# A change to a kernel

A Trainium2 kernel in raw Bass. Each change is traced through the code before it is run; then its result is given, and at the end why.

## The inputs

From the reference program:

~~~python
kernel_name = 'mk_flamingo_gated_d1_seqx_r4_5b9086'
~~~

The reference program's inputs, by name, type and shape:

~~~text
x: float32 [4, 512, 256]
ctx_1024: float32 [4, 512, 256]
g_xattn: float32 [1]
g_ffn: float32 [1]
L0_xattn_Wq: float32 [256, 256]
L0_xattn_bq: float32 [256]
L0_xattn_Wk: float32 [256, 256]
L0_xattn_bk: float32 [256]
L0_xattn_Wv: float32 [256, 256]
L0_xattn_bv: float32 [256]
L0_xattn_Wo: float32 [256, 256]
L0_xattn_bo: float32 [256]
L0_ffn_q_node_w: float32 [15, 256]
L0_ffn_q_node_b: float32 [15]
L0_ffn_q_w1: float32 [16, 256, 64]
L0_ffn_q_b1: float32 [16, 64]
L0_ffn_q_w2: float32 [16, 64, 256]
L0_ffn_q_b2: float32 [16, 256]
L0_ffn_k_node_w: float32 [15, 256]
L0_ffn_k_node_b: float32 [15]
L0_ffn_k_w1: float32 [16, 256, 64]
L0_ffn_k_b1: float32 [16, 64]
L0_ffn_k_w2: float32 [16, 64, 256]
L0_ffn_k_b2: float32 [16, 256]
L0_ffn_v_node_w: float32 [15, 256]
L0_ffn_v_node_b: float32 [15]
L0_ffn_v_w1: float32 [16, 256, 64]
L0_ffn_v_b1: float32 [16, 64]
L0_ffn_v_w2: float32 [16, 64, 256]
L0_ffn_v_b2: float32 [16, 256]
~~~

## The kernel

This version passes the check below. Parts that the changes do not touch are left out, as marked.

~~~python
import concourse.bass as bass
from concourse import mybir
from contextlib import ExitStack
F32 = mybir.dt.float32
BF16 = mybir.dt.bfloat16
I32 = mybir.dt.int32
ALU = mybir.AluOpType
ACT = mybir.ActivationFunctionType
AX = mybir.AxisListType
P = 128
B, S, D = 4, 512, 256
H, HD = 16, 16
TB = S // P
T = B * TB
KT = D // P
HG = 4
NG = H // HG
STRIP = 32
VW = HD + 1
VROW = H * VW + STRIP - VW
# ... lines 21 to 31 stand in the diff
MASKED = -1e30
Q_PARTS = [0, 0, 0, 1, 1, 2]
K_PARTS = [0, 1, 2, 0, 1, 0]
ROWS = HD * len(Q_PARTS)
ROWS_MAX = ROWS + 3
WIDTH = [S - P * j for j in range(TB)]
START = [sum(WIDTH[:j]) for j in range(TB)]
SEEN = sum(WIDTH)
MAX_UNITS = [(0, [0, 1, 2, 3]), (1, [0, 1]), (1, [2, 3])] + [(i, [h]) for i in (2, 3) for h in range(HG)]
EXP_UNITS = [(j, [h]) for j in (0, 1) for h in range(HG)] + [(2, [0, 1]), (2, [2, 3]), (3, [0, 1, 2, 3])]
NU = len(MAX_UNITS)
# ... lines 43 to 51 stand in the diff
def build(nc, x, ctxt, g_x, g_f, wq, bq, wk, bk, wv, bv, wo, bo, trees, out):
    xr = x.rearrange("b (t p) d -> b p t d", p=P)
# ... lines 54 to 60 stand in the diff
        def sb(name, shape, dt=F32):
            return stack.enter_context(nc.sbuf_tensor(name, shape, dt))
        def pb(name, shape, dt=F32):
            return stack.enter_context(nc.psum_tensor(name, shape, dt))
        def sem(name):
            return stack.enter_context(nc.semaphore(name))
        X = sb("X", [P, T, D])
        XS = sb("XS", [P, T, D])
        XT = sb("XT", [P, KT, S])
# ... lines 70 to 76 left out
        Q32 = sb("Q32", [P, 4, S])
        PARTS = sb("PARTS", [P, 4, 3, S], BF16)
        QK = sb("QK", [P, 2, 2, H * S], BF16)
        VA = sb("VA", [P, 2, TB, VROW])
        PT = sb("PT", [P, 2, HG, SEEN])
        AT = sb("AT", [P, NG, S])
        OT = sb("OT", [P, 2, S])
        ident = sb("ident", [P, P])
        identb = sb("identb", [P, P], BF16)
# ... lines 86 to 88 left out
        onesb = sb("onesb", [P, P], BF16)
        iota_row = sb("iota_row", [P, P])
# ... lines 91 to 96 left out
        tg = sb("tg", [P, 2])
        stats = sb("stats", [P, T, 6])
# ... lines 99 to 102 left out
        MX = sb("MX", [P, 2, NG, TB, HG])
# ... lines 104 to 106 left out
        SC = sb("SC", [P, T, SETS * NODES])
        POSI = sb("POSI", [P, T * SETS], I32)
        LEAFI = MX[:, :, :, :, :].rearrange("p n g t h -> p (n g t h)").bitcast(I32)[:, 0:NT]
        CX = [XS[:, TB * (B - 1):TB * B, :]] * (B - 1) + [Q32[:, 0:2, :].rearrange("p c (t d) -> p (c t) d", d=D)]
        pt0 = PT[:, 0, :, :].rearrange("p h s -> p (h s)")
        pt1 = PT[:, 1, :, :].rearrange("p h s -> p (h s)")
# ... lines 113 to 117 left out
        W1 = QK[:, 0, :, :].rearrange("p a n -> p (a n)").bitcast(F32)[:, 0:SETS * LEAVES * 2 * HID]
        W2 = [QK[:, 1, 0, :].bitcast(F32), QK[:, 1, 1, :].bitcast(F32), pt0[:, 0:LEAVES * D]]
        used = [0]
        def carve(region, cols, dt=F32):
            words = cols * (2 if dt == BF16 else 4) // 4
            used[0] += words
            part = region[:, used[0] - words:used[0]]
            return part if dt == F32 else part.bitcast(dt)
        vaf = VA[:, :, :, :].rearrange("p a t c -> p (a t c)")
        atf = AT[:, :, :].rearrange("p g s -> p (g s)")
# ... lines 128 to 155 stand in the diff
        def y_rows(s, t):
            return (YQ[t // (T // 2)][:, t % (T // 2), :], XS[:, t, :], YV[:, t, :])[s]
        YT = [XT, CT]
        PR = Q32[:, 0:2, :]
        PRT = Q32[:, 2:4, :]
# ... lines 161 to 164 left out
        ps_exp = pb("ps_exp", [P, EXP_BANKS, 512])
        ps_max = pb("ps_max", [P, MAX_BANKS, 512])
        ps_pv = pb("ps_pv", [P, 512])
        ps_a = pb("ps_a", [P, 512])
        ps_d = pb("ps_d", [P, 512])
# ... lines 170 to 173 left out
        x_in = [sem(f"x_in{b}") for b in range(B)]
        c_in = [sem(f"c_in{b}") for b in range(B)]
        w_in = [sem(f"w_in{n}") for n in range(4)]
        small_in = sem("small_in")
        bias_in = sem("bias_in")
        node_in = sem("node_in")
        consts = sem("consts")
        ones_in = sem("ones_in")
        bob_ready = sem("bob_ready")
        xb_ready = sem("xb_ready")
        tanh_done = sem("tanh_done")
        bias_done = sem("bias_done")
        a_full, a_free = sem("a_full"), sem("a_free")
        d_full, d_free = sem("d_full"), sem("d_free")
        xn_ready = sem("xn_ready")
        chain_dve, chain_act, chain_pool = sem("chain_dve"), sem("chain_act"), sem("chain_pool")
        parts_ready = sem("parts_ready")
        parts_out = [sem(f"parts_out{n}") for n in range(2)]
        qk_in = [sem(f"qk_in{n}") for n in range(2)]
        max_full, max_free = sem("max_full"), sem("max_free")
        mp_ready = sem("mp_ready")
        mt_in = [sem(f"mt_in{n}") for n in range(2)]
        exp_full, exp_free = sem("exp_full"), sem("exp_free")
        pv_done = sem("pv_done")
# ... lines 198 to 208 stand in the diff
        y_out = [sem(f"y_out{n}") for n in range(YSR)]
        u_in = [[sem(f"u_in{s}{b}") for b in range(B)] for s in range(SETS)]
        ta_full, ta_free, td_full, td_free = (sem(n) for n in ("ta_full", "ta_free", "td_full", "td_free"))
        s_full, s_max, s_exp, p_full, p_free, o_full, out_ready = (
            sem(n) for n in ("s_full", "s_max", "s_exp", "p_full", "p_free", "o_full", "out_ready"))
# ... lines 214 to 220 stand in the diff
                ("d", ("node", 0)), ("a", ("b1", 0))]
        uses += front(0, ["xt", "ct", "q", "k", "v"]) + front(1, ["xt", "ct", "q", "k", "v"]) + [("a", ("m", 0))]
        for b in range(B):
            ahead = b + 2 if b + 2 < B else None
            if ahead:
                uses += front(ahead, ["xt"])
            uses += [("a", ("m", NG * b + 1))]
            if ahead:
# ... lines 229 to 243 left out
        turn = {}
# ... lines 245 to 247 left out
        emptied = dict(a=a_free, d=d_free)
        filled = dict(a=a_full, d=d_full)
        bank_of = {what: bank for bank, what in uses}
        scratch = dict(a=ps_a, d=ps_d)
        def claim(pe, what):
            if turn[what]:
                pe.wait_ge(emptied[bank_of[what]], turn[what])
            return scratch[bank_of[what]]
# ... lines 256 to 261 stand in the diff
        block = stack.enter_context(nc.Block())
        @block.sync
        def _(sp):
            sp.dma_start(X[:, 0:TB, :], xr[0]).then_inc(x_in[0], 16)
            sp.dma_start(CX[0], cr[0]).then_inc(c_in[0], 16)
            for n, w in enumerate((wq, wk, wv, wo)):
                sp.dma_start(RAW[n], w.rearrange("(a p) d -> p a d", p=P)).then_inc(w_in[n], 16)
            sp.dma_start(X[:, TB:2 * TB, :], xr[1]).then_inc(x_in[1], 16)
            sp.dma_start(X[:, 2 * TB:3 * TB, :], xr[2]).then_inc(x_in[2], 16)
            sp.dma_start(X[:, 3 * TB:4 * TB, :], xr[3]).then_inc(x_in[3], 16)
            sp.wait_ge(consts, 3)
# ... lines 273 to 276 left out
            def bounce_out(b):
                for c in range(4):
                    sp.wait_ge(parts_ready, 4 * b + c + 1)
                    sp.dma_start(parts_dram[b, c // 2, :, P * (c % 2):P * (c % 2 + 1), :].rearrange("n p s -> p n s"),
                                 PARTS[:, c, :, :]).then_inc(parts_out[c // 2], 16)
            def bounce_in(b):
                if b >= 2:
                    sp.wait_ge(exp_full, NU * NG * (b - 1))
                for s, used in enumerate((Q_PARTS, K_PARTS)):
                    sp.wait_ge(parts_out[s], 32 * (b + 1))
# ... lines 287 to 289 left out
            def load_ctx(b):
                sp.wait_ge(a_full, turn["ct", b - 1, 0] + 1)
                sp.wait_ge(d_full, turn["ct", b - 1, 1] + 1)
                if b == B - 1:
                    sp.wait_ge(parts_ready, 4 * b)
                sp.dma_start(CX[b], cr[b]).then_inc(c_in[b], 16)
            load_ctx(1)
            bounce_out(0)
            bounce_in(0)
# ... lines 299 to 309 stand in the diff
                if b + 3 < B:
                    load_ctx(b + 3)
                if b + 2 < B:
                    bounce_in(b + 2)
                if b == B - 2:
                    sp.wait_ge(exp_full, NU * NG * (B - 1))
                    for s in range(SETS):
                        sp.dma_start(W1[:, LEAVES * 2 * HID * s:LEAVES * 2 * HID * (s + 1)].rearrange("p (l n) -> p l n", l=LEAVES),
                                     trees[s][2].rearrange("l (p j) h -> p l (j h)", j=2)).then_inc(w1_in, 16)
            for s in range(SETS):
                if s == 0:
                    sp.wait_ge(exp_full, NU * NG * B)
                if s == 2:
                    sp.wait_ge(pv_done, TB * NG * B)
                sp.dma_start(W2[s][0:HID, :].rearrange("p (l d) -> p l d", l=LEAVES),
# ... lines 325 to 338 stand in the diff
                    sp.wait_ge(y_free, r + 1)
                    sp.dma_start(ys_dram[r // PAIRS][rows(r), :].rearrange("(k p) d -> p k d", p=P),
                                 YS[:, r % YSR, 0:n, :]).then_inc(y_out[r % YSR], 16)
            for n in range(T):
                sp.wait_ge(out_ready, n + 1)
                sp.dma_start(outr[n // TB, :, n % TB, :], X[:, n, :]).then_inc(out_done, 16)
            sp.wait_ge(out_done, 16 * T)
        @block.gpsimd
        def _(pool):
            links = 0
            def link(ins):
                nonlocal links
                links += 1
                ins.then_inc(chain_pool, 1)
                pool.wait_ge(chain_pool, links)
            made = 0
            def const(ins):
                nonlocal made
                made += 1
                ins.then_inc(consts, 1)
# ... lines 359 to 378 left out
            def split(b):
                for c in range(4):
                    bank, what = ("a", "d")[c % 2], (("q", "k")[c // 2], b, c % 2)
                    pool.wait_ge(emptied[bank], turn[what] + 1)
                    link(nc.gpsimd.tensor_tensor(Q32[:, c, :], Q32[:, c, :], PARTS[:, c, 0, :], ALU.subtract))
                    link(nc.gpsimd.tensor_copy(PARTS[:, c, 1, :], Q32[:, c, :]))
                    nc.gpsimd.tensor_tensor(PARTS[:, c, 2, :], Q32[:, c, :], PARTS[:, c, 1, :],
                                            ALU.subtract).then_inc(parts_ready, 1)
                    pool.wait_ge(parts_ready, 4 * b + c + 1)
# ... lines 388 to 391 left out
            nc.gpsimd.tensor_scalar(bob[:, :], bob[:, :], tg[:, 0:1], None, ALU.mult).then_inc(bob_ready, 1)
            pool.wait_ge(bob_ready, 1)
            for b in range(B):
                pool.wait_ge(xn_ready, XN1_TURN(b))
                xb = X[:, TB * b:TB * (b + 1), :]
                nc.gpsimd.tensor_tensor(xb, xb, bob[:, :].unsqueeze(1).to_broadcast([P, TB, D]), ALU.add).then_inc(xb_ready, 1)
# ... lines 398 to 414 stand in the diff
                    c = t * SETS + s
                    if s < SETS - 1:
# ... lines 417 to 423 stand in the diff
            with nc.allow_non_contiguous_dma(reason="three vectors of 256 elements"):
                act.dma_start(bias[:, 0, :], bq.rearrange("(a p) -> p a", p=P)).then_inc(bias_in, 16)
                act.dma_start(bias[:, 1, :], bk.rearrange("(a p) -> p a", p=P)).then_inc(bias_in, 16)
            def small(dst, src):
                act.dma_start(dst, src).then_inc(small_in, 16)
            small(gates[:, 0:1], g_x.to_broadcast([P, 1]))
            small(gates[:, 1:2], g_f.to_broadcast([P, 1]))
            small(bvb[:, :], bv.rearrange("(a d) -> a d", a=1).to_broadcast([P, D]))
            for s in range(SETS):
                small(nbb[:, NODES * s:NODES * (s + 1)],
                      trees[s][1].rearrange("(a d) -> a d", a=1).to_broadcast([P, NODES]))
                act.dma_start(RAWN[NODES * s:NODES * (s + 1), :], trees[s][0]).then_inc(node_in, 16)
# ... lines 436 to 439 left out
            def evac(what, dst, src, func=ACT.Copy, **kw):
                act.wait_ge(a_full, turn[what] + 1)
                nc.scalar.activation(dst, src, func, **kw).then_inc(a_free, 1)
            wide = ps_a[:, :].rearrange("p (a s) -> p a s", a=KT)
# ... lines 444 to 447 left out
            nc.scalar.activation(tg[:, :], gates[:, :], ACT.Tanh).then_inc(tanh_done, 1)
            def evac_parts(what, c, s):
                act.wait_ge(a_full, turn[what] + 1)
# ... lines 451 to 494 left out
            for b in range(B):
                for hg in range(NG):
# ... lines 497 to 499 left out
                    for u, (j, heads) in enumerate(EXP_UNITS):
# ... lines 501 to 503 left out
                        nc.scalar.activation(
                            PT[:, grp % 2, heads[0]:heads[-1] + 1, START[j]:START[j] + w],
                            ps_exp[:, k % EXP_BANKS, 0:w * len(heads)].rearrange("p (h s) -> p h s", h=len(heads)),
                            ACT.Exp).then_inc(exp_free, 1)
# ... lines 508 to 517 left out
                        if b + 2 < B:
                            if NU * hg + u == XT_AT + 2:
                                evac_xt(b + 2)
                            if NU * hg + u == CT_AT + 2:
                                evac_ct(b + 2)
                            if NU * hg + u == Q_AT + 2:
                                evac_q(b + 2)
                            if NU * hg + u == K_AT + 2:
# ... lines 526 to 543 stand in the diff
                    act.wait_ge(h_full, r + 1)
                    if r >= 2:
                        act.wait_ge(y_full, r - 1)
                    for k, j in enumerate(slots(r)):
                        half = slice(HID * k, HID * (k + 1))
                        last = nc.scalar.activation(HT[0:HID, r % 2, k, :], ps_max[half, r % 2, 0:P], ACT.Relu,
                                                    bias=B1T[half, bass.ds(leaf[k] + LEAVES * (j // SLOTS), 1)])
                    last.then_inc(ht_free, 1)
            for n in range(T + 1):
                b = n // TB
                if n < T and n % TB == 0:
                    if b:
                        act.wait_ge(s_full, TB * b)
                    for s in range(2):
                        act.wait_ge(ta_full, 2 * b + s + 1)
                        nc.scalar.activation(YT[s][:, 0, :], ps_exp[:, 0, :], ACT.Copy).then_inc(ta_free, 1)
                if n < T:
# ... lines 561 to 563 left out
                    nc.scalar.activation(PR[:, n % 2, :], ps_max[:, n % 2, :], ACT.Exp, bias=negm[:, n % 2:n % 2 + 1],
                                         scale=D ** -0.5, accum_out=esum[:, n % 2:n % 2 + 1]).then_inc(s_exp, 1)
# ... lines 566 to 572 left out
        def _(pe):
            pe.wait_ge(consts, 2)
            def transposes(what, srcs, idn=ident, dt=F32):
                ps = claim(pe, what)
                ps = ps[:, :] if dt == F32 else ps[:, :].bitcast(dt)
                at = 0
# ... lines 579 to 597 left out
            def project(b, nm, wt, src, what):
                for m in range(KT):
                    ps = claim(pe, (nm, b, m))
# ... lines 601 to 611 left out
            def project_v(b):
                for u in range(2):
                    ps = claim(pe, ("v", b, u))
# ... lines 615 to 624 left out
            def max_unit(b, n):
# ... lines 626 to 632 left out
                ps = ps_max[:, k % MAX_BANKS, 0:w * len(heads)].rearrange("p (h s) -> p h s", h=len(heads))
# ... lines 634 to 661 left out
            def pv(b, hg, j):
                grp = NG * b + hg
                if hg == 0 and j == 0:
                    pe.wait_ge(d_free, turn["v", b, 1] + 1)
# ... lines 666 to 668 left out
                pe.wait_ge(exp_free, NU * grp + last + 1)
# ... lines 670 to 675 left out
            def minus_max(grp):
                pe.wait_ge(mp_ready, grp + 1)
                transposes(("m", grp), [MP[:, grp % 2, t, :, :].rearrange("p n h -> p (n h)") for t in range(TB)], identb,
                           BF16)
            def by_token(b, hg):
# ... lines 681 to 689 stand in the diff
                        pe.wait_ge(a_free, turn["aot", b, 0] + 1)
                        pe.wait_ge(d_free, turn["aot", b, 1] + 1)
                    for t in range(2):
                        for k in range(KT):
# ... lines 694 to 700 stand in the diff
                    transposes(("x2t", b, k), [XS[:, TB * b + t, P * k:P * (k + 1)] for t in range(TB)])
            def node_scores_pe(b):
                ps = claim(pe, ("n", b, 0))
                pe.wait_ge(a_free, turn["x2t", b, 0] + 1)
                pe.wait_ge(d_free, turn["x2t", b, 1] + 1)
                w = SETS * NODES
                for t in range(TB):
                    for k in range(KT):
                        last = nc.tensor.matmul(ps[:, w * t:w * (t + 1)], XT[:, k, P * t:P * (t + 1)], NODET[:, k, :],
                                                start=(k == 0), stop=(k == KT - 1))
                last.then_inc(d_full, 1)
# ... lines 712 to 721 left out
            for b in range(B):
# ... lines 723 to 727 left out
                for n in range(NU * NG + PV_LAG):
# ... lines 729 to 749 left out
                    if b and n == X2T_AT:
                        second_norm_pe(b - 1)
                    if b and n == NODE_AT:
                        node_scores_pe(b - 1)
                by_token(b, NG - 1)
# ... lines 755 to 787 stand in the diff
                                     start=True, stop=True)
# ... lines 789 to 802 stand in the diff
                if 0 <= r < NP:
                    for s in range(SETS):
                        if SLOTS * s in slots(r):
# ... lines 806 to 809 left out
                    for k, j in enumerate(slots(r)):
# ... lines 811 to 859 left out
        def _(dve):
            links = 0
            def link(ins):
                nonlocal links
                links += 1
                ins.then_inc(chain_dve, 1)
                dve.wait_ge(chain_dve, links)
# ... lines 867 to 894 left out
            def second_norm(b, step):
                if step < LN_STEPS:
                    row_stats(TB * b, TB * (b + 1), step)
                elif step < LN_STEPS + TB:
                    ins = normed(TB * b + step - LN_STEPS)
# ... lines 900 to 908 left out
            def evac(what, fn):
                dve.wait_ge(d_full, turn[what] + 1)
                fn().then_inc(d_free, 1)
            def copy(dst, src):
                return lambda: nc.vector.tensor_copy(dst, src)
            wide = ps_d[:, :].rearrange("p (a s) -> p a s", a=KT)
# ... lines 915 to 949 left out
            def split_max(grp):
                b, hg = divmod(grp, NG)
                dve.wait_ge(max_free, NU * (grp + 1))
                if grp >= 2:
                    dve.wait_ge(a_full, turn["m", grp - 2] + 1)
# ... lines 955 to 959 left out
                nc.vector.tensor_tensor(m[2], MR[:, 1], m[1], ALU.subtract).then_inc(mp_ready, 1)
# ... lines 961 to 965 left out
            def normalise(b, hg):
                if hg == 0 and b:
                    dve.wait_ge(a_full, turn["aot", b - 1, 0] + 1)
                    dve.wait_ge(d_full, turn["aot", b - 1, 1] + 1)
                dve.wait_ge(d_full, turn["t", b, hg] + 1)
                o = ps_d[:, :].rearrange("p (n c) -> p n c", c=STRIP)
                link(nc.vector.reciprocal(rden[:, :], o[:, :, HD]))
                nc.vector.tensor_tensor(
                    AO[:, :, HG * HD * hg:HG * HD * (hg + 1)].rearrange("p t (h c) -> p t h c", c=HD),
                    o[:, :, 0:HD].rearrange("p (t h) c -> p t h c", h=HG),
                    rden[:, :].rearrange("p (t h) -> p t h", h=HG).unsqueeze(3).to_broadcast([P, TB, HG, HD]),
                    ALU.mult).then_inc(d_free, 1)
# ... lines 978 to 990 stand in the diff
                for t in range(TB):
                    last = nc.vector.tensor_tensor(SC[:, TB * b + t, :], ps_d[:, w * t:w * (t + 1)], nbb[:, :], ALU.add)
                last.then_inc(d_free, 1)
            dve.wait_ge(x_in[0], 16)
            for step in range(LN_STEPS):
                row_stats(0, TB, step)
            norm_in(0)
            dve.wait_ge(bias_in, 32)
            nc.vector.tensor_scalar(bias[:, 0, :], bias[:, 0, :], QSCALE[0], None, ALU.mult).then_inc(bias_done, 1)
# ... lines 1000 to 1011 left out
            for step in range(LN_STEPS):
                row_stats(TB, T, step)
# ... lines 1014 to 1016 left out
            evac_q(1)
            evac_k(1)
# ... lines 1019 to 1024 stand in the diff
                for k in range(NU * NG + PV_LAG):
                    if k < NU * NG:
                        maxima(NU * NG * b + k + LEAD)
                    if k > NU and k % NU == PV_LAG + 3:
                        normalise(b, k // NU - 1)
# ... lines 1030 to 1038 left out
                    if b:
                        if LN_AT <= k:
                            second_norm(b - 1, k - LN_AT)
                        if k == X2T_AT + 2:
# ... lines 1043 to 1122 stand in the diff
                        dve.wait_ge(y_out[r % YSR], 16 * (r // YSR))
                    nc.vector.tensor_copy(YS[:, r % YSR, 0:n, :].rearrange("p k d -> p (k d)"),
                                          ps_y(r)[:, 0:n * D]).then_inc(y_free, 1)
            for n in range(T + 2):
                b = n // TB
                if n < T and n % TB == 0:
                    if b:
                        dve.wait_ge(s_full, TB * b)
                    for s in range(2):
                        dve.wait_ge(td_full, 2 * b + s + 1)
                        nc.vector.tensor_copy(YT[s][:, 1, :], ps_exp[:, 1, :]).then_inc(td_free, 1)
                if n < T:
                    dve.wait_ge(s_full, n + 1)
                    link(nc.vector.tensor_reduce(m2[:, n % 2:n % 2 + 1], ps_max[:, n % 2, :], AX.X, ALU.max))
                    nc.vector.tensor_scalar(negm[:, n % 2:n % 2 + 1], m2[:, n % 2:n % 2 + 1], -(D ** -0.5), None,
                                            ALU.mult).then_inc(s_max, 1)
# ... lines 1139 to 1155 left out
def kernel(**inputs):
# ... lines 1157 to 1162 left out
    for name in _INS:
        a = _np.ascontiguousarray(inputs[name])
        arrays[f"in_{name}_dram"] = a
        args.append(nc.dram_tensor(f"in_{name}_dram", a.shape, _mybir.dt.from_np(a.dtype), kind="ExternalInput").ap())
# ... lines 1167 to 1171 left out
~~~

## The check

Each version is built for the chip and then run in the instruction-level simulator with its race detector on. The run must end, and the outputs must be finite and agree with the reference within bounds. A version can fail by a data race, a semaphore race, a deadlock, NaN or inf, wrong values, a read of memory that it has not written, or a refusal by the build. The simulator fills memory that was never written with NaN and refuses most reads of bytes that still belong to an earlier tile.

## Change 1, to the kernel above

~~~diff
--- before.py
+++ after.py
@@ -21,11 +21,11 @@
 LEAVES, HID, DEPTH = 16, 64, 4
 NODES = LEAVES - 1
 SETS = 3
-SLOTS = B * S // P + LEAVES - 1
+SLOTS = T + LEAVES - 1
 NT = SETS * SLOTS
 PAIRS = (SLOTS + 1) // 2
 NP = SETS * PAIRS
-FILLS = -(-SLOTS * P // (B * S))
+LOADS = T // 2
 GXR = 4
 YSR = 4
 EPS = 1e-5
@@ -43,9 +43,11 @@
 assert NU == len(EXP_UNITS)
 MAX_BANKS, EXP_BANKS = 2, 3
 PV_LAG = 3
+LOAD_LEAD = 3
 WARM = {0: 10, 1: 6}
 LEAD = 18
-LN_STEPS = 21
+LN_STEPS = 17
+ROUTE_STEPS = 9
 LN_AT, X2T_AT, NODE_AT = 1, 31, 35
 XT_AT, CT_AT, Q_AT, K_AT = 2, 9, 13, 21
 MINUS_AT = [13 - LEAD + 11 * n for n in range(1, 5)]
@@ -54,7 +56,7 @@
     cr = ctxt.rearrange("b (t p) d -> b p t d", p=P)
     outr = out.rearrange("b (t p) d -> b p t d", p=P)
     parts_dram = nc.dram_tensor("parts_dram", (B, 2, 3, D, S), BF16, kind="Internal").ap()
-    xs_dram = [nc.dram_tensor(f"xs_dram{s}", (SLOTS * P, D), F32, kind="Internal").ap() for s in range(SETS)]
+    xs_dram = [nc.dram_tensor(f"xs_dram{s}", (B * S, D), F32, kind="Internal").ap() for s in range(SETS)]
     ys_dram = [nc.dram_tensor(f"ys_dram{s}", (SLOTS * P, D), F32, kind="Internal").ap() for s in range(SETS)]
     stack = ExitStack()
     with stack:
@@ -128,28 +130,33 @@
         def va(n, t):
             return VA[:, n, t, 0:H * VW].rearrange("p (h c) -> p h c", c=VW)
         TS = T * SETS
-        GO = carve(vaf, TS * NODES + 0, BF16).rearrange("p (n k) -> p n k", k=NODES)
-        LV = [carve(vaf, TS * 2 ** d, BF16).rearrange("p (n k) -> p n k", k=2 ** d) for d in (1, 2, 3, 4)]
+        q32f = Q32[:, :, :].rearrange("p c s -> p (c s)")
+        GO = carve(q32f, TS * NODES, BF16).rearrange("p (n k) -> p n k", k=NODES)
+        LV = [carve(q32f, TS * 2 ** d, BF16).rearrange("p (n k) -> p n k", k=2 ** d) for d in (1, 2, 3, 4)]
+        CUM = carve(q32f, TS * LEAVES, BF16)
+        used[0] = 0
         ONE16 = carve(vaf, LEAVES)
         TOT = carve(vaf, SETS * LEAVES)
         CEND = carve(vaf, SETS * LEAVES)
         BEG = carve(vaf, SETS * LEAVES)
         POSF = carve(vaf, TS)
-        TOTI = carve(vaf, SETS * LEAVES, I32)
+        ENDS = carve(vaf, SETS * LEAVES)
+        LEAFOF = carve(vaf, TS)
         LEAFF = carve(vaf, SETS * SLOTS)
         assert used[0] <= vaf.shape[1] and SLOTS % 2
         used[0] = 0
-        CUM = [carve(atf, TS * LEAVES, BF16) for _ in range(2)]
         RK = carve(atf, TS * LEAVES)
-        LEQ = Q32[:, 2:4, :].rearrange("p t d -> p (t d)")[:, 0:TS * SLOTS // 2].bitcast(BF16)
         used[0] = 0
-        GX = carve(pt1, GXR * 2 * D).rearrange("p (n k d) -> p n k d", n=GXR, k=2)
-        GXT = carve(pt1, 2 * 2 * D).rearrange("p (n k a c) -> p n k a c", n=2, k=2, a=2)
+        GX = Q32[:, :, :].rearrange("p c s -> p (c s)").rearrange("p (n k d) -> p n k d", n=GXR, k=2)
+        GXS = XT[:, :, :].rearrange("p k s -> p (k s)").rearrange("p (n k a c) -> p n k a c", n=2, k=2, a=2)
+        GXT = carve(pt1, T * D)
         W1S = carve(pt1, 2 * 2 * 2 * HID).rearrange("p (n k d) -> p n k d", n=2, k=2)
         HT = carve(pt1, 2 * 2 * P).rearrange("p (n k d) -> p n k d", n=2, k=2)
         assert used[0] <= pt1.shape[1]
         used[0] = 0
         partsf = PARTS[:, :, :, :].rearrange("p c n s -> p (c n s)").bitcast(F32)
+        LEQ = carve(partsf, SETS * SLOTS * LEAVES, BF16)
+        POSY = carve(partsf, TS, I32)
         YS = carve(partsf, YSR * 2 * D).rearrange("p (n k d) -> p n k d", n=YSR, k=2)
         YQ = [region[:, 0:T // 2 * D].rearrange("p (t d) -> p t d", d=D) for region in (vaf, atf)]
         YV = QK[:, 1, 0, :].bitcast(F32).rearrange("p (t d) -> p t d", t=T)
@@ -198,11 +205,10 @@
         ot_ready = sem("ot_ready")
         out_done = sem("out_done")
         xs_out = [sem(f"xs_out{s}") for s in range(SETS)]
-        filled_in = sem("filled_in")
         w1_in = sem("w1_in")
         w2_in = [sem(f"w2_in{n}") for n in range(SETS)]
-        sel_ready, rank_full, pos_ready, leaf_ready = (
-            sem(n) for n in ("sel_ready", "rank_full", "pos_ready", "leaf_ready"))
+        sel_ready, rank_full, pos_ready, leaf_ready, pos_y_ready = (
+            sem(n) for n in ("sel_ready", "rank_full", "pos_ready", "leaf_ready", "pos_y_ready"))
         gx_in = [sem(f"gx_in{n}") for n in range(GXR)]
         xt_full, xt_free, h_full, w1_ready, ht_free, y_full, y_free = (
             sem(n) for n in ("xt_full", "xt_free", "h_full", "w1_ready", "ht_free", "y_full", "y_free"))
@@ -214,7 +220,7 @@
         def front(b, names):
             return [(bank, (name, b, m)) for name in names for m, bank in enumerate("dd" if name == "v" else "ad")]
         def back(b):
-            return [("a", ("aot", b, 0)), ("d", ("aot", b, 1)), ("d", ("o", b, 0)), ("d", ("o", b, 1))]
+            return [("a", ("aot", b, 0)), ("d", ("aot", b, 1)), ("d", ("o", b, 0)), ("a", ("o", b, 1))]
         def scores(b):
             return [("a", ("x2t", b, 0)), ("d", ("x2t", b, 1)), ("d", ("n", b, 0))]
         uses = [("a", ("w", 0)), ("d", ("w", 1)), ("a", ("w", 2)), ("d", ("w", 3)),
@@ -256,6 +262,13 @@
         def slots(p):
             first = SLOTS * (p // PAIRS) + 2 * (p % PAIRS)
             return [first] if p % PAIRS == PAIRS - 1 else [first, first + 1]
+        def turned_at(u):
+            s, n = divmod(u, LOADS)
+            return n if s == 0 else PAIRS * (s - 1) + LOADS + 5 + n
+        turns = {turned_at(u): u for u in range(SETS * LOADS)}
+        loads = {}
+        for u in range(SETS * LOADS):
+            loads.setdefault(max(0, turned_at(u) - LOAD_LEAD), []).append(u)
         def rows(p):
             first = 2 * P * (p % PAIRS)
             return slice(first, first + P * len(slots(p)))
@@ -299,11 +312,6 @@
             bounce_out(1)
             load_ctx(2)
             bounce_in(1)
-            for s in range(SETS):
-                for n in range(FILLS):
-                    lo, hi = B * S * n, min(B * S * (n + 1), SLOTS * P)
-                    sp.dma_start(xs_dram[s][lo:hi, :], x.rearrange("b s d -> (b s) d")[0:hi - lo, :]
-                                 ).then_inc(filled_in, 16)
             for b in range(B):
                 if b + 2 < B:
                     bounce_out(b + 2)
@@ -325,14 +333,16 @@
                              trees[s][4].rearrange("l h d -> h l d")).then_inc(w2_in[s], 16)
                 sp.dma_start(W2[s][HID:HID + 1, :], trees[s][5].rearrange("(a l) d -> a (l d)", a=1)).then_inc(w2_in[s], 16)
             for i in range(NP + GXR + 1):
-                if i < NP:
-                    n = len(slots(i))
-                    sp.wait_ge(xs_out[i // PAIRS], 16 * T)
-                    if i >= GXR:
-                        sp.wait_ge(xt_full, i - GXR + 1)
-                    sp.dma_start(GX[:, i % GXR, 0:n, :],
-                                 xs_dram[i // PAIRS][rows(i), :].rearrange("(k p) d -> p k d", p=P)
-                                 ).then_inc(gx_in[i % GXR], 16)
+                for u in loads.get(i, []):
+                    s, n = divmod(u, LOADS)
+                    if u == 0:
+                        sp.wait_ge(pos_y_ready, 1)
+                    sp.wait_ge(xs_out[s], 16 * T)
+                    if u >= GXR:
+                        sp.wait_ge(xt_full, u - GXR + 1)
+                    sp.dma_start(GX[:, u % GXR, :, :],
+                                 xs_dram[s][2 * P * n:2 * P * (n + 1), :].rearrange("(k p) d -> p k d", p=P)
+                                 ).then_inc(gx_in[u % GXR], 16)
                 r = i - GXR - 1
                 if r >= 0:
                     n = len(slots(r))
@@ -398,17 +408,20 @@
                 if b + 2 < B:
                     split(b + 2)
             pool.wait_ge(xn_ready, XN2_TURN(B - 1))
-            pool.wait_ge(filled_in, 16 * FILLS * SETS)
-            pool.wait_ge(pos_ready, 1)
             for s in range(SETS):
+                pool.wait_ge(pos_ready, 1 if s == 0 else 2)
                 for t in range(T):
                     c = t * SETS + s
                     if s:
-                        pool.wait_ge(xt_full, PAIRS * (s - 1) + 1 + 2 * t // 3)
+                        ahead = t // 2 - 2 if s == 1 else 10 + 3 * t // 4
+                        if ahead > 0:
+                            pool.wait_ge(h_full, ahead)
                     nc.gpsimd.indirect_dma_start(
                         out=xs_dram[s][:, :], out_offset=bass.IndirectOffsetOnAxis(ap=POSI[:, c:c + 1], axis=0),
                         in_=XS[:, t, :], in_offset=None).then_inc(xs_out[s], 16)
             for s in range(SETS):
+                if s == 0:
+                    pool.wait_ge(pos_y_ready, 1)
                 for n in range(YSR):
                     pool.wait_ge(y_out[n], 16 * len(range(n, PAIRS * (s + 1), YSR)))
                 for t in range(T):
@@ -417,7 +430,7 @@
                         pool.wait_ge(y_full, min(PAIRS * (s + 1) + 4 + t, NP - 1))
                     nc.gpsimd.indirect_dma_start(
                         out=y_rows(s, t), out_offset=None, in_=ys_dram[s][:, :],
-                        in_offset=bass.IndirectOffsetOnAxis(ap=POSI[:, c:c + 1], axis=0)).then_inc(
+                        in_offset=bass.IndirectOffsetOnAxis(ap=POSY[:, c:c + 1], axis=0)).then_inc(
                             u_in[s][t // TB], 16)
         @block.scalar
         def _(act):
@@ -526,18 +539,19 @@
                                 evac_k(b + 2)
                 evac_pv(b, NG - 1)
                 if b:
-                    act.wait_ge(d_full, turn["o", b - 1, 1] + 1)
+                    act.wait_ge(a_full, turn["o", b - 1, 1] + 1)
                 evac(("aot", b, 0), AOT[:, 0, :], ps_a[:, :])
             evac(("x2t", B - 1, 0), XT[:, 0, :], ps_a[:, :])
             act.wait_ge(leaf_ready, 1)
             for i in range(NP + 1):
-                if i < NP:
-                    n = len(slots(i))
-                    act.wait_ge(xt_full, i + 1)
-                    if i >= 2:
-                        act.wait_ge(h_full, i - 1)
-                    nc.scalar.activation(GXT[:, i % 2, 0:n, :, :].rearrange("p k a c -> p (k a c)"),
-                                         ps_exp[:, i % 2, 0:n * D], ACT.Copy).then_inc(xt_free, 1)
+                if i in turns:
+                    u = turns[i]
+                    s, n = divmod(u, LOADS)
+                    act.wait_ge(xt_full, u + 1)
+                    if s:
+                        act.wait_ge(w1_ready, PAIRS * (s - 1) + LOADS + n + 1)
+                    nc.scalar.activation(GXT[:, D * (T - 2 - 2 * n):D * (T - 2 * n)], ps_exp[:, u % 2, :], ACT.Copy
+                                         ).then_inc(xt_free, 1)
                 r = i - 1
                 if r >= 0:
                     leaf = [nc.scalar.value_load(LEAFI[0:1, j:j + 1], min_val=0, max_val=LEAVES - 1) for j in slots(r)]
@@ -681,9 +695,13 @@
                 pe.wait_ge(ot_ready, NG * b + hg + 1)
                 transposes(("t", b, hg), [OT[:, (NG * b + hg) % 2, P * j:P * (j + 1)] for j in range(TB)])
             def back_pe(b):
+                if b == B - 1:
+                    hold(2)
                 pe.wait_ge(d_free, turn["t", b, NG - 1] + 1)
                 for k in range(KT):
                     transposes(("aot", b, k), [AO[:, t, P * k:P * (k + 1)] for t in range(TB)])
+                if b == B - 1:
+                    hold(3)
                 for u in range(2):
                     ps = claim(pe, ("o", b, u))
                     if u == 0:
@@ -694,7 +712,11 @@
                             last = nc.tensor.matmul(ps[:, D * t:D * (t + 1)],
                                                     AOT[:, k, P * (2 * u + t):P * (2 * u + t + 1)], WOT[:, k, :],
                                                     start=(k == 0), stop=(k == KT - 1))
-                    last.then_inc(d_full, 1)
+                    last.then_inc(filled[bank_of["o", b, u]], 1)
+            def hold(n):
+                for _ in range(n):
+                    nc.tensor.matmul(ps_max[:, 0, :], identb[:, :], onesb[:, :].unsqueeze(1).to_broadcast([P, TB, P]),
+                                     start=True, stop=True)
             def second_norm_pe(b):
                 pe.wait_ge(xn_ready, XN2_TURN(b))
                 for k in range(KT):
@@ -755,33 +777,40 @@
                 if b + 2 < B:
                     project_v(b + 2)
                 back_pe(b)
-            second_norm_pe(B - 1)
-            node_scores_pe(B - 1)
-            pe.wait_ge(sel_ready, 1)
             w = SETS * LEAVES
-            sel, cum = LV[3].rearrange("p n k -> p (n k)"), CUM[1]
-            for half in range(2):
+            sel = LV[3].rearrange("p n k -> p (n k)")
+            def rank(half):
                 ps = ps_exp[:, half, 0:T // 2 * w]
                 nc.tensor.matmul(ps, trib[:, :], sel[:, T // 2 * w * half:T // 2 * w * (half + 1)], start=True,
                                  stop=False, skip_group_check=True)
                 lo = w if half == 0 else 0
                 nc.tensor.matmul(ps[:, lo:T // 2 * w], onesb[:, :],
-                                 cum[:, T // 2 * w * half + lo - w:T // 2 * w * (half + 1) - w], start=False,
+                                 CUM[:, T // 2 * w * half + lo - w:T // 2 * w * (half + 1) - w], start=False,
                                  stop=True, skip_group_check=True)
-            nc.tensor.matmul(ps_exp[:, 2, 0:w], onesb[:, :], cum[:, w * (T - 1):w * T], start=True,
+            pe.wait_ge(sel_ready, 1)
+            pe.wait_ge(exp_free, NU * NG * B)
+            rank(0)
+            hold(18)
+            second_norm_pe(B - 1)
+            hold(2)
+            node_scores_pe(B - 1)
+            pe.wait_ge(sel_ready, 2)
+            rank(1)
+            nc.tensor.matmul(ps_exp[:, 2, 0:w], onesb[:, :], CUM[:, w * (T - 1):w * T], start=True,
                              stop=True).then_inc(rank_full, 1)
             pe.wait_ge(w1_in, 48)
             pe.wait_ge(leaf_ready, 1)
             leaf = {}
             for i in range(NP + 2):
-                if i < NP:
-                    pe.wait_ge(gx_in[i % GXR], 16 * (i // GXR + 1))
-                    if i >= 2:
-                        pe.wait_ge(xt_free, i - 1)
-                    for k in range(len(slots(i))):
+                if i in turns:
+                    u = turns[i]
+                    pe.wait_ge(gx_in[u % GXR], 16 * (u // GXR + 1))
+                    if u >= 2:
+                        pe.wait_ge(xt_free, u - 1)
+                    for k in range(2):
                         for a in range(2):
-                            last = nc.tensor.transpose(ps_exp[:, i % 2, D * k + P * a:D * k + P * (a + 1)],
-                                                       GX[:, i % GXR, k, a:D:2], ident[:, :])
+                            last = nc.tensor.transpose(ps_exp[:, u % 2, D * (1 - k) + P * a:D * (1 - k) + P * (a + 1)],
+                                                       GX[:, u % GXR, k, a:D:2], ident[:, :])
                     last.then_inc(xt_full, 1)
                 for _ in range(WARM.get(i, 0)):
                     nc.tensor.matmul(ps_pv[:, :], identb[:, :], onesb[:, :].unsqueeze(1).to_broadcast([P, TB, P]),
@@ -789,14 +818,13 @@
                 r = i - 1
                 if 0 <= r < NP:
                     leaf[r] = [nc.tensor.value_load(LEAFI[0:1, j:j + 1], min_val=0, max_val=LEAVES - 1) for j in slots(r)]
-                    pe.wait_ge(xt_free, r + 1)
                     pe.wait_ge(w1_ready, r + 1)
                     if r >= 2:
                         pe.wait_ge(ht_free, r - 1)
                     for a in range(2):
                         for k in range(len(slots(r))):
                             last = nc.tensor.matmul(ps_max[HID * k:HID * (k + 1), r % 2, 0:P],
-                                                    W1S[:, r % 2, k, HID * a:HID * (a + 1)], GXT[:, r % 2, k, a, :],
+                                                    W1S[:, r % 2, k, HID * a:HID * (a + 1)], GXS[:, r % 2, k, a, :],
                                                     start=(a == 0), stop=(a == 1), skip_group_check=True)
                     last.then_inc(h_full, 1)
                 r = i - 2
@@ -978,13 +1006,21 @@
             def evac_back(b):
                 dve.wait_ge(tanh_done, 1)
                 evac(("aot", b, 1), copy(AOT[:, 1, :], ps_d[:, :]))
+                if b == B - 1:
+                    nc.vector.memset(ONE16, 1.0)
+                    link(nc.vector.memset(HT[HID:HID + 1, :, :, :], 1.0))
                 dve.wait_ge(xb_ready, b + 1)
-                xb = X[:, TB * b:TB * (b + 1), :]
-                for u in range(2):
-                    evac(("o", b, u), lambda: nc.vector.scalar_tensor_tensor(
-                        out=xb[:, 2 * u:2 * u + 2, :], in0=wide, scalar=tg[:, 0:1], in1=xb[:, 2 * u:2 * u + 2, :],
-                        op0=ALU.mult, op1=ALU.add))
-                dve.wait_ge(d_free, turn["o", b, 1] + 1)
+                for u, (ps, full, free) in enumerate(((ps_d, d_full, d_free), (ps_a, a_full, a_free))):
+                    pair = X[:, TB * b + 2 * u:TB * b + 2 * u + 2, :]
+                    dve.wait_ge(full, turn["o", b, u] + 1)
+                    nc.vector.scalar_tensor_tensor(
+                        out=pair, in0=ps[:, :].rearrange("p (a s) -> p a s", a=KT), scalar=tg[:, 0:1], in1=pair,
+                        op0=ALU.mult, op1=ALU.add).then_inc(free, 1)
+                    dve.wait_ge(free, turn["o", b, u] + 1)
+                    if b == B - 1:
+                        for t in range(TB * b + 2 * u, TB * b + 2 * u + 2):
+                            last = nc.vector.bn_stats(stats[:, t, :], X[:, t, :])
+                        link(last)
             def evac_scores(b):
                 w = SETS * NODES
                 dve.wait_ge(d_full, turn["n", b, 0] + 1)
@@ -1019,6 +1055,41 @@
             evac_v(1)
             for k in range(LEAD):
                 maxima(k)
+            w = SETS * LEAVES
+            sel = LV[3].rearrange("p n k -> p (n k)")
+            def route(first, last, step):
+                lo, hi = SETS * first, SETS * last
+                if step == 0:
+                    if first == 0:
+                        dve.wait_ge(parts_ready, 4 * B)
+                    link(nc.vector.tensor_scalar(GO[:, lo:hi, :].rearrange("p n k -> p (n k)"),
+                                                 SC[:, first:last, :].rearrange("p t n -> p (t n)"), 0.0, None, ALU.is_ge))
+                elif step == 1:
+                    link(nc.vector.tensor_copy(LV[0][:, lo:hi, 1], GO[:, lo:hi, 0]))
+                elif step == 2:
+                    link(nc.vector.tensor_scalar(LV[0][:, lo:hi, 0], GO[:, lo:hi, 0], -1.0, 1.0, ALU.mult, ALU.add))
+                elif step < ROUTE_STEPS:
+                    d, c = (step - 1) // 2, step % 2
+                    child = LV[d][:, lo:hi, :].rearrange("p n (k c) -> p n k c", c=2)
+                    if c:
+                        link(nc.vector.tensor_tensor(child[:, :, :, 1], LV[d - 1][:, lo:hi, :],
+                                                     GO[:, lo:hi, 2 ** d - 1:2 ** (d + 1) - 1], ALU.mult))
+                    else:
+                        link(nc.vector.tensor_tensor(child[:, :, :, 0], LV[d - 1][:, lo:hi, :], child[:, :, :, 1],
+                                                     ALU.subtract))
+                elif step < ROUTE_STEPS + last - first:
+                    t = first + step - ROUTE_STEPS
+                    if t == 0:
+                        ins = nc.vector.tensor_copy(CUM[:, 0:w], sel[:, 0:w])
+                    else:
+                        ins = nc.vector.tensor_tensor(CUM[:, w * t:w * (t + 1)], CUM[:, w * (t - 1):w * t],
+                                                      sel[:, w * t:w * (t + 1)], ALU.add)
+                    if t == last - 1:
+                        ins.then_inc(sel_ready, 1)
+                        if last < T:
+                            dve.wait_ge(sel_ready, 1)
+                    else:
+                        link(ins)
             for b in range(B):
                 if b + 2 < B:
                     norm_in(b + 2)
@@ -1043,80 +1114,93 @@
                             evac(("x2t", b - 1, 1), copy(XT[:, 1, :], ps_d[:, :]))
                         if k == NODE_AT + 2:
                             evac_scores(b - 1)
+                    if b == B - 1 and k > NODE_AT + 2:
+                        for step in range(3):
+                            route(0, T - TB, 3 * (k - NODE_AT - 3) + step)
                 normalise(b, NG - 1)
                 if b + 2 < B:
                     evac_v(b + 2)
                 evac_back(b)
-            for step in range(LN_STEPS + TB):
+            for step in range(1, LN_STEPS + TB):
                 second_norm(B - 1, step)
             evac(("x2t", B - 1, 1), copy(XT[:, 1, :], ps_d[:, :]))
             evac_scores(B - 1)
+            dve.wait_ge(d_free, turn["n", B - 1, 0] + 1)
+            for step in range(ROUTE_STEPS + TB):
+                route(T - TB, T, step)
             def fin_row(r):
                 dve.wait_ge(o_full, r + 1)
                 nc.vector.scalar_tensor_tensor(out=X[:, r, :], in0=ps_y(r)[:, 0:D], scalar=rd[:, r % 2, 1:2],
                                                in1=X[:, r, :], op0=ALU.mult, op1=ALU.add).then_inc(out_ready, 1)
-            link(nc.vector.memset(ONE16, 1.0))
-            link(nc.vector.memset(HT[HID:HID + 1, :, :, :], 1.0))
-            go = SC[:, :, :].rearrange("p t n -> p (t n)")
-            link(nc.vector.tensor_scalar(GO.rearrange("p n k -> p (n k)"), go, 0.0, None, ALU.is_ge))
-            link(nc.vector.tensor_copy(LV[0][:, :, 1], GO[:, :, 0]))
-            link(nc.vector.tensor_scalar(LV[0][:, :, 0], GO[:, :, 0], -1.0, 1.0, ALU.mult, ALU.add))
-            for d in range(1, DEPTH):
-                child = LV[d].rearrange("p n (k c) -> p n k c", c=2)
-                link(nc.vector.tensor_tensor(child[:, :, :, 1], LV[d - 1], GO[:, :, 2 ** d - 1:2 ** (d + 1) - 1], ALU.mult))
-                link(nc.vector.tensor_tensor(child[:, :, :, 0], LV[d - 1], child[:, :, :, 1], ALU.subtract))
-            sel = LV[3].rearrange("p n k -> p (n k)")
-            w = SETS * LEAVES
-            src = sel
-            for d in range(DEPTH):
-                dst, m = CUM[d % 2], w * 2 ** d
-                nc.vector.tensor_copy(dst[:, 0:m], src[:, 0:m])
-                last = nc.vector.tensor_tensor(dst[:, m:], src[:, m:], src[:, 0:T * w - m], ALU.add)
-                if d == DEPTH - 1:
-                    last.then_inc(sel_ready, 1)
-                else:
-                    link(last)
-                src = dst
             dve.wait_ge(rank_full, 1)
-            link(nc.vector.tensor_scalar(TOTI, ps_exp[:, 2, 0:w], P - 1.0, None, ALU.add))
-            link(nc.vector.tensor_scalar(TOTI, TOTI, P.bit_length() - 1, None, ALU.arith_shift_right))
-            link(nc.vector.tensor_copy(TOT, TOTI))
+            link(nc.vector.tensor_copy(TOT, ps_exp[:, 2, 0:w]))
             for s in range(SETS):
                 lo, hi = LEAVES * s, LEAVES * (s + 1)
                 last = nc.vector.tensor_tensor_scan(CEND[:, lo:hi], ONE16, TOT[:, lo:hi], 0.0, ALU.mult, ALU.add)
             link(last)
             link(nc.vector.tensor_tensor(BEG, CEND, TOT, ALU.subtract))
-            for half in range(2):
-                last = nc.vector.scalar_tensor_tensor(
-                    out=RK.rearrange("p (t n) -> p t n", t=T)[:, T // 2 * half:T // 2 * (half + 1), :],
-                    in0=BEG.unsqueeze(1).to_broadcast([P, T // 2, w]), scalar=float(P),
-                    in1=ps_exp[:, half, 0:T // 2 * w].rearrange("p (t n) -> p t n", n=w), op0=ALU.mult, op1=ALU.add)
+            rank4 = RK.rearrange("p (t s k) -> p t s k", t=T, s=SETS)
+            sel4 = LV[3].rearrange("p (t s) k -> p t s k", s=SETS)
+            posf, posi = (v.rearrange("p (t s) -> p t s", s=SETS) for v in (POSF, POSI[:, :]))
+            for lo, hi in ((0, 1), (1, SETS)):
+                first = BEG.rearrange("p (s k) -> p s k", s=SETS)[:, lo:hi, :]
+                for half in range(2):
+                    at = slice(T // 2 * half, T // 2 * (half + 1))
+                    last = nc.vector.scalar_tensor_tensor(
+                        out=rank4[:, at, lo:hi, :], in0=first.unsqueeze(1).to_broadcast([P, T // 2, hi - lo, LEAVES]),
+                        scalar=1.0, op0=ALU.mult, op1=ALU.add,
+                        in1=ps_exp[:, half, 0:T // 2 * w].rearrange("p (t s k) -> p t s k", t=T // 2, s=SETS)[:, :, lo:hi, :])
+                link(last)
+                link(nc.vector.tensor_tensor(rank4[:, :, lo:hi, :], rank4[:, :, lo:hi, :], sel4[:, :, lo:hi, :], ALU.mult))
+                link(nc.vector.tensor_reduce(posf[:, :, lo:hi], rank4[:, :, lo:hi, :], AX.X, ALU.add))
+                nc.vector.tensor_copy(posi[:, :, lo:hi], posf[:, :, lo:hi]).then_inc(pos_ready, 1)
+            leaf_row = iota_row[:, 0:LEAVES]
+            link(nc.vector.tensor_scalar(LEAFOF[:, 0:LEAVES], leaf_row, 1.0 / P, None, ALU.add))
+            for s in range(SETS):
+                lo, hi = LEAVES * s, LEAVES * (s + 1)
+                last = nc.vector.scalar_tensor_tensor(out=ENDS[:, lo:hi], in0=CEND[:, lo:hi], scalar=1.0 / P,
+                                                      in1=LEAFOF[:, 0:LEAVES], op0=ALU.mult, op1=ALU.add)
             link(last)
-            link(nc.vector.tensor_tensor(RK, RK, sel, ALU.mult))
-            link(nc.vector.tensor_reduce(POSF, RK.rearrange("p (n k) -> p n k", k=LEAVES), AX.X, ALU.add))
-            nc.vector.tensor_copy(POSI[:, :], POSF).then_inc(pos_ready, 1)
             leq = LEQ.rearrange("p (s n k) -> p s n k", s=SETS, n=SLOTS)
             for s in range(SETS):
                 last = nc.vector.tensor_tensor(
-                    leq[:, s], CEND[:, LEAVES * s:LEAVES * (s + 1)].unsqueeze(1).to_broadcast([P, SLOTS, LEAVES]),
+                    leq[:, s], ENDS[:, LEAVES * s:LEAVES * (s + 1)].unsqueeze(1).to_broadcast([P, SLOTS, LEAVES]),
                     iota_row[:, 0:SLOTS].unsqueeze(2).to_broadcast([P, SLOTS, LEAVES]), ALU.is_le)
             link(last)
             link(nc.vector.tensor_reduce(LEAFF, LEQ.rearrange("p (n k) -> p n k", k=LEAVES), AX.X, ALU.add))
-            nc.vector.tensor_scalar(LEAFI, LEAFF, LEAVES - 1.0, None, ALU.min).then_inc(leaf_ready, 1)
+            nc.vector.scalar_tensor_tensor(
+                out=LEAFI.rearrange("p (s n) -> p s n", s=SETS),
+                in0=iota_row[:, 0:SLOTS].unsqueeze(1).to_broadcast([P, SETS, SLOTS]), scalar=1.0 - T,
+                in1=LEAFF.rearrange("p (s n) -> p s n", s=SETS), op0=ALU.add, op1=ALU.max).then_inc(leaf_ready, 1)
+            link(nc.vector.tensor_tensor(RK.rearrange("p (n k) -> p n k", k=LEAVES), LV[3],
+                                         leaf_row.unsqueeze(1).to_broadcast([P, TS, LEAVES]), ALU.mult))
+            link(nc.vector.tensor_reduce(LEAFOF, RK.rearrange("p (n k) -> p n k", k=LEAVES), AX.X, ALU.add))
+            nc.vector.scalar_tensor_tensor(out=POSY, in0=LEAFOF, scalar=float(P), in1=POSF, op0=ALU.mult,
+                                           op1=ALU.add).then_inc(pos_y_ready, 1)
             dve.wait_ge(leaf_ready, 1)
             dve.wait_ge(w1_in, 48)
+            def leaves_of(i):
+                return [nc.vector.value_load(LEAFI[0:1, j:j + 1], min_val=max(0, j % SLOTS - T + 1),
+                                             max_val=min(LEAVES - 1, j % SLOTS)) for j in slots(i)]
+            leaf = leaves_of(0)
             for i in range(NP + 2):
                 if i < NP:
-                    leaf = [nc.vector.value_load(LEAFI[0:1, j:j + 1], min_val=0, max_val=LEAVES - 1) for j in slots(i)]
+                    s, n = divmod(i, PAIRS)
                     if i >= 2:
                         dve.wait_ge(h_full, i - 1)
-                    for k, j in enumerate(slots(i)):
+                    for k in range(len(slots(i))):
+                        nc.vector.tensor_copy(W1S[:, i % 2, k, :],
+                                              W1[:, bass.ds(leaf[k] * (2 * HID) + LEAVES * 2 * HID * s, 2 * HID)])
+                    dve.wait_ge(xt_free, LOADS * s + min(n, LOADS - 1) + 1)
+                    for k in range(len(slots(i))):
                         last = nc.vector.tensor_copy(
-                            W1S[:, i % 2, k, :],
-                            W1[:, bass.ds(leaf[k] * (2 * HID) + LEAVES * 2 * HID * (j // SLOTS), 2 * HID)])
+                            GXS[:, i % 2, k, :, :].rearrange("p a c -> p (a c)"),
+                            GXT[:, bass.ds(leaf[k] * D + D * (T - 1 - 2 * n - k), D)])
                     last.then_inc(w1_ready, 1)
+                    if i + 1 < NP:
+                        leaf = leaves_of(i + 1)
                 r = i - 2
-                if 0 <= r < NP:
+                if r >= 0:
                     n = len(slots(r))
                     dve.wait_ge(y_full, r + 1)
                     if r >= YSR:
~~~

### Trace

1. Hunks in order.
- Constants: SLOTS = 16+15 = 31 (same value), LOADS = 8, LN_STEPS 21→17, ROUTE_STEPS = 9, LOAD_LEAD = 3.
- xs_dram shrinks to 2048 rows.
- GO, LV and CUM move into Q32. GX becomes all of Q32 and GXS all of XT. GXT grows to T*D in pt1. LEQ and POSY go into PARTS.
- filled_in goes and pos_y_ready comes.
- `("o", b, 1)` moves from bank d to bank a.
- turned_at, turns and loads are new.
- SP fills go, and SP loads follow `loads`.
- Pool scatter waits change, and its gathers use POSY.
- ACT turns blocks into GXT.
- PE gains hold(), a split rank and transposes by `turns`.
- DVE: evac_back does per-tile bn_stats, route() is staged inside the b = 3 loop, positions and leaves are recomputed, and GXS copies are added.

2. Space. Q32 holds 2048 words: GO 360 + LV 720 + CUM 384 = 1464. GX is 4*2*256 = 2048. pt1 is 4*1280 = 5120 words: GXT 4096 + W1S 512 + HT 512 = 5120, an exact fit, and the assert allows equality. PARTS is 3072 words: LEQ 744 + POSY 48 + YS 2048 = 2840. GXS is 2*2*2*128 = 1024 words, the size of XT. All fit.

3. Does bank a for o1 mix two incrementers of a_free unsafely? ACT frees aot0, and `claim` makes PE wait for that before o1. DVE frees o1 after `dve.wait_ge(full, turn["o", b, u] + 1)`. The next claim of a waits for that count. Each increment is ordered behind the previous one through PE. AOT[:, 0] reuse is covered by `act.wait_ge(a_full, turn["o", b - 1, 1] + 1)`.

4. SP loads. Here turned_at gives 0..7, 13..20 and 29..36. u = 0..3 load at i = 0, u = 4 at i = 1 (wait xt_full 1), u = 8 at i = 10 and u = 16 at i = 26. Does SP, held at i = 10 for xs_out[1], starve Pool? Pool needs at most h_full 7//1-2 for t = 15, that is 15//2-2 = 5, from pair 4, whose loads are u ≤ 4. For s = 2 the largest is 10+45//4 = 21, pair 20, needing only u ≤ 15, loaded by i = 17. No cycle.

5. GX over GO, LV and CUM: u = 0 waits pos_y_ready, which follows the last LV[3] read (the linked RK multiply). CUM reads on PE precede rank_full. Closed.

6. GXT window. Block t sits at 15-t: `D * (1 - k)` swaps the pair inside `D*(T-2-2n)`. Slot j with leaf l reads position l+15-j, block j-l. Block 2n+1 is last read by slot 2n+16, pair n+8. ACT waits w1_ready 16(s-1)+8+n+1, exactly that pair. DVE pair 16 waits xt_free 9, supplied at ACT i = 13, whose own need is w1_ready 9. Closed, with no deadlock. Pair 32 waits 17, from i = 29.

7. Leaf arithmetic. ENDS = CEND/128 + l + 1/128, so slot ≥ floor(CEND/128)+1+l moves to leaf l+1. A token at position p in leaf l is in slot p//128 + l, and both inequalities hold. ENDS[15] = 31 + 1/128 > 30, so LEAFF ≤ 15. `op1=ALU.max` with slot-15 keeps the block ≤ 15. POSY = p + 128*l ≤ 3967 < 3968. The value_load bounds hold.

8. hold() writes ps_max bank 0. Could DVE still be reading maxima there? PE passed `pe.wait_ge(mp_ready, grp + 1)` for group 15, and split_max waits max_free 11*16. All readers are done.

9. rank(0) needs sel tiles 0..7 and CUM 0..6. sel_ready 1 comes at t = 11. rank(1) waits sel_ready 2. ps_exp is freed by exp_free 176*1 = NU*NG*B. Good.

10. ONE16 and HT memsets in evac_back(3) come after normalise(3,3), which waits for the transposes of OT behind the last PV. VA and PT readers are finished.

11. Who writes SC before route(0, 12) reads it? evac_scores(2) runs at k = NODE_AT+2 = 37 in b = 3, writing SC tiles 8..11 on DVE; its end is only `last.then_inc(d_free, 1)`, with no DVE wait. route begins at k = 38 with step 0, `tensor_scalar(GO[:, lo:hi, :]..., SC[:, first:last, :]...)` over tiles 0..11. Its only wait is `dve.wait_ge(parts_ready, 4 * B)`, Pool's count from split(3), which was issued long before and does not cover DVE's own writes.

12. Does anything between close it? At k = 38, maxima is called with 132+38+18 = 188, beyond the last unit 175. normalise needs k % 11 == 6, but 38 % 11 = 5. second_norm gets step 37, past LN_STEPS+TB = 21. X2T_AT+2 = 33 and NODE_AT+2 = 37 do not match. Lines 1030 to 1038 are unprinted; no printed line puts a DVE wait there.

13. Is program order on DVE enough? The Trainium skill's VectorE page says the drain does not make a same-engine read after write safe, and a consecutive op can read the writer's tail stale. The kernel wraps such steps in link(). Step 0's read begins directly behind the four adds, and the last one writes tile 11, which it reads.

14. Contrast at the tail: before route(12, 16) stands `dve.wait_ge(d_free, turn["n", B - 1, 0] + 1)`, which orders the same pair of instructions there. The b = 2 scores have no counterpart. The old code read SC only after two linked memsets, which waited behind evac_scores; those links have moved to evac_back.

15. Remaining. evac_back waits on free before bn_stats, and link(last) follows. second_norm(3) starts at step 1; row_stats is unprinted, so whether 17 steps suffice cannot be judged. W1S and GXS reuse waits h_full i-1. LEQ over PARTS is ordered after parts_out through SP, qk_in, PE and rank_full.

16. Weighing: the printed lines leave one unordered DVE write then read of SC at k = 37/38, the same on every schedule, and it is met before the tail. Only an unprinted wait or explicit drain could close it. The race detector is expected to report it as a data race.

Verdict before the run: it fails with a data race (chance of passing: 31 in 100).

### Result

The version failed with a data race.

~~~text
RaceCondition: Single-core race (core 0)
READ(SC) without proper synchronization with prior op WRITE(SC) which is DVE instruction #508, but this READ is only synchronized with DVE instructions through #507.
Prior Instruction I-9071 : DVE TensorTensor wait:S[d_full]>=53 out=[dt.float32@SC_set+360:[[720, 128], [1, 45]]] in=[dt.float32@ps_d_set:[[512, 128], [1, 45]], dt.float32@nbb_set:[[45, 128], [1, 45]]] op=AluOpType.add 
Current Instruction I-9076 : DVE TensorScalarPtr wait:S[parts_ready]>=16 out=[dt.bfloat16@Q32_set:[[4096, 128], [1, 540]]] in=[dt.float32@SC_set:[[720, 128], [1, 540]], 0] op0=AluOpType.is_ge reverse0=False op1=AluOpType.bypass reverse1=False apply_transpose=False is_tensor_scalar_addr=False is_scalar_tensor_tensor=False is_tensor_tensor_scan=False negate_second_output=False  update:S[chain_dve]++1
~~~

## Trying a fix

Step 11 found it: #508 is the tile 11 add of evac_scores(2), writing SC+360 after d_full 53, while route's step 0 reads SC tiles 0 to 11 behind parts_ready 16 only, synchronized through #507. The repair needs the d_free wait that step 14 shows at the tail.

~~~diff
--- before.py
+++ after.py
@@ -1063,4 +1063,5 @@
                     if first == 0:
                         dve.wait_ge(parts_ready, 4 * B)
+                        dve.wait_ge(d_free, turn["n", B - 2, 0] + 1)
                     link(nc.vector.tensor_scalar(GO[:, lo:hi, :].rearrange("p n k -> p (n k)"),
                                                  SC[:, first:last, :].rearrange("p t n -> p (t n)"), 0.0, None, ALU.is_ge))
~~~

The last SC add carries the increment that the new wait counts, so step 0 follows all twelve tiles. That increment is already issued on DVE, so no deadlock arises; no space or count changes. Batch 3 has its own wait at the tail. The risk is a second fault hidden behind this one, in the unprinted row_stats, the moved buffers or the dynamic GXT reads. The printed waits there appear closed, so passing is the likelier outcome. Chance of passing: 70 in 100.

The patched version passed the check.

The run confirms that one `d_free` wait ends the reported race; the patched version was not run on a chip. It cures the fault: the count is the last add's own increment. The first try's cause errs in "#508 is the tile 11 add": SC+360 is 8 × 45, so #508 is tile 8's, the first of four adds. Nothing of the change is given up; DVE only waits for those adds before the `is_ge`. No other printed place needs mending.

## Why change 1 failed

The deciding rule is in the message: a DVE read needs a wait, a link or an explicit drain that covers the earlier DVE write. The Trainium skill's VectorE page supports it, saying that the drain does not make a same-engine read after write safe. Before the change, the linked memsets after `evac_scores(B - 1)` stood between the adds and the `is_ge`.

Whether a chip suffers is unclear: the page says one intervening DVE op removes the staleness, and tile 11, written last, is also read late in a 540-element stream.

The trace in hindsight. The verdict was right. Steps 11 to 14 decided it. On recount, two side remarks are off, and neither changes a conclusion. Step 4's u ≤ 4 leaves out that PE at i = 5 transposes u = 5 before pair 4's matmuls; SP loads u = 5 at i = 2, so there is still no cycle. Step 14 says that the links of both memsets moved to `evac_back`, but there only the HT memset is linked and the ONE16 memset stands bare before it. Step 12 rested on left-out lines ("no printed line puts a DVE wait there"); the result settles that none covered the adds. Step 15's doubt whether 17 statistics steps suffice is settled for the simulator by the patched version, which differs from the failing one only in the `d_free` wait. No second fault showed.

To carry over. When work is moved from a kernel's tail into an earlier loop, list which waits or linked instructions used to stand between each producer and its moved reader, same-engine pairs included, and check each call site for an explicit drain, or for a wait or link that covers that producer, through its own increment or, as the old memsets did here, through that of a later compute instruction on the same engine.
